# A change to a kernel

A Trainium2 kernel in raw Bass. Each change is traced through the code before it is run; then its result is given, and at the end why.

## The inputs

From the reference program:

~~~python
kernel_name = 'mk_xattn_seq_d4_seqx_r8_71b4a1'
~~~

The reference program's inputs, by name, type and shape:

~~~text
x: float32 [8, 256, 128]
ctx_512: float32 [8, 64, 64]
mask_BxSxS_ik0: int32 [8, 256, 256]
mask_Bx1xS2_if1: int32 [8, 1, 64]
L0_xattn_Wq: float32 [128, 128]
L0_xattn_Wk: float32 [128, 64]
L0_xattn_Wv: float32 [128, 64]
L0_xattn_Wo: float32 [128, 128]
L0_xattn_gate_w1: float32 [64, 192]
L0_xattn_gate_b1: float32 [64]
L0_xattn_gate_w2: float32 [1, 64]
L0_xattn_gate_b2: float32 [1]
L0_xattn_ent_w: float32 [1, 128]
L0_xattn_ent_b: float32 [1]
L0_xattn_ln_scale: float32 [128]
L0_xattn_ln_bias: float32 [128]
L0_xattn_mem_pos_embed: float32 [1, 64, 128]
L1_xattn_Wq: float32 [128, 128]
L1_xattn_bq: float32 [128]
L1_xattn_Wk: float32 [64, 128]
L1_xattn_bk: float32 [128]
L1_xattn_Wv: float32 [64, 128]
L1_xattn_bv: float32 [128]
L1_xattn_Wo: float32 [128, 128]
L1_xattn_bo: float32 [128]
L2_xattn_norm_g: float32 [128]
L2_xattn_norm_b: float32 [128]
L2_xattn_sa_kv: float32 [6, 128, 2048]
L2_xattn_sa_q: float32 [6, 128, 1024]
L2_xattn_sa_ow: float32 [6, 1024, 128]
L2_xattn_sa_ob: float32 [6, 128]
L2_xattn_ca_kv: float32 [6, 64, 2048]
L2_xattn_ca_q: float32 [6, 128, 1024]
L2_xattn_ca_ow: float32 [6, 1024, 128]
L2_xattn_ca_ob: float32 [6, 128]
L2_xattn_ff_w1: float32 [6, 128, 512]
L2_xattn_ff_b1: float32 [6, 512]
L2_xattn_ff_w2: float32 [6, 512, 128]
L2_xattn_ff_b2: float32 [6, 128]
L2_xattn_pre_g: float32 [6, 128]
L2_xattn_pre_b: float32 [6, 128]
L3_xattn_Wq: float32 [128, 128]
L3_xattn_bq: float32 [128]
L3_xattn_Wk: float32 [64, 128]
L3_xattn_bk: float32 [128]
L3_xattn_Wv: float32 [64, 128]
L3_xattn_bv: float32 [128]
L3_xattn_gamma: float32 [128]
L3_xattn_beta: float32 [128]
~~~

## The kernel

This version passes the check below. Parts that the changes do not touch are left out, as marked.

~~~python
from contextlib import ExitStack
import numpy as np
import concourse.bass as bass
from concourse import mybir
F32 = mybir.dt.float32
F32R = mybir.dt.float32r
BF16 = mybir.dt.bfloat16
I32 = mybir.dt.int32
ALU = mybir.AluOpType
ACT = mybir.ActivationFunctionType
AX = mybir.AxisListType
NB, SEQ, DM = 8, 256, 128
NCTX, DC = 64, 64
TOK = NB * SEQ
NT = TOK // 128
NLAYER, NH, HD, FF = 6, 16, 64, 512
NHP = NH // 2
CK = NB * NCTX
H0 = 16
NG, GT = 4, 4
GTOK = GT * 128
NEG = -float(2 ** 33)
BIG = 3.0e38
COLS = ["gate_b1", "gate_b2", "ent_b", "l1_bq", "l1_bk", "l1_bv", "l3_bq", "l3_bk", "norm_g", "norm_b"]
COL = {n: i for i, n in enumerate(COLS)}
PRE_G, PRE_B, FFB = len(COLS), len(COLS) + NLAYER, len(COLS) + 2 * NLAYER
NCOL = FFB + NLAYER * 4
ROWS = ["ln_scale", "ln_bias", "l1_bo"]
ROWS3 = ["l3_bv", "l3_gamma", "l3_beta"]
ROW = {n: i for r in (ROWS, ROWS3) for i, n in enumerate(r)}
# ... lines 31 to 34 left out
def offsets(parts):
    at, out = 0, {}
    for name, rows, n in parts:
# ... lines 38 to 40 left out
class Queues:
# ... lines 42 to 45 left out
    def put(self, engine, call, after=(), signal=True, by=1, sem=None):
        waits = []
        for s, v in flat(after):
            if v > self.waited[engine].get(s, 0):
                self.waited[engine][s] = v
                waits = [w for w in waits if w[0] != s] + [(s, v)]
        sem = sem or engine
        if signal:
            self.count[sem] = self.count.get(sem, 0) + by
        self.work[engine].append((waits, call, sem if signal else None, by))
        return (sem, self.count.get(sem, 0))
    def run(self, engine, handle, sems):
        for waits, call, sem, by in self.work[engine]:
# ... lines 59 to 61 left out
            if sem:
                ins.then_inc(sems[sem], by)
def flat(after):
    if isinstance(after, tuple) and len(after) == 2 and isinstance(after[0], str):
        return [after]
    out = []
    for a in after:
        out += flat(a)
    return out
class Ring:
    def __init__(self, views):
        self.views, self.at = views, 0
        self.freed, self.held = [[] for _ in views], [False] * len(views)
    def take(self):
        if all(self.held):
            raise ValueError("every buffer is held")
        while self.held[self.at]:
            self.at = (self.at + 1) % len(self.views)
        i = self.at
        self.held[i] = True
        self.at = (i + 1) % len(self.views)
        return i, self.views[i], self.freed[i]
    def free(self, i, after):
        self.freed[i], self.held[i] = flat(after), False
class Background:
    def __init__(self):
        self.chains = []
    def start(self, chain):
        self.chains.append(chain)
    def tick(self, times=1):
        for _ in range(times):
            for chain in list(self.chains):
                try:
# ... lines 95 to 100 stand in the diff
def decoder_kernel(nc, A, out):
    q = Queues(["pe", "act", "dve", "pool", "sp"])
    ctx = ExitStack()
    with ctx:
        def sb(name, shape, dt=F32):
            return ctx.enter_context(nc.sbuf_tensor(name, shape, dt))
        def mm(o, l, r, start=True, stop=True, after=(), signal=False):
            return q.put("pe", lambda e: e.matmul(o, l, r, start=start, stop=stop), after, signal)
        def mm3(o, l, r, after=(), signal=False, more=False):
            mm(o, l[0], r[0], True, False, after)
            mm(o, l[0], r[1], False, False)
            return mm(o, l[1], r[0], False, not more, (), signal)
        def tr(o, i, after=(), signal=False):
            return q.put("pe", lambda e: e.transpose(o, i, ident[:, :]), after, signal)
        def act(o, i, f=ACT.Copy, bias=0.0, scale=1.0, accum=None, after=()):
            if f == ACT.Copy:
                return q.put("act", lambda e: e.copy(o, i), after)
            if accum is None:
                return q.put("act", lambda e: e.activation(o, i, f, bias=bias, scale=scale), after)
            return q.put("act", lambda e: e.activation(o, i, f, bias=bias, scale=scale, accum_out=accum), after)
        def copy(eng, o, i, after=()):
            if eng == "act":
                return act(o, i, after=after)
            return q.put(eng, lambda e: e.tensor_copy(o, i), after)
        def tt(eng, o, a, b, op, after=()):
            return q.put(eng, lambda e: e.tensor_tensor(o, a, b, op), after)
        def ts(eng, o, a, s1, s2, op0, op1=None, after=()):
            if op1 is None:
                return q.put(eng, lambda e: e.tensor_scalar(o, a, s1, None, op0), after)
            return q.put(eng, lambda e: e.tensor_scalar(o, a, s1, s2, op0, op1), after)
        def stt(o, a, s, b, op0, op1, after=()):
            return q.put("dve", lambda e: e.scalar_tensor_tensor(out=o, in0=a, scalar=s, in1=b, op0=op0, op1=op1), after)
        def red(o, i, op, after=()):
            return q.put("dve", lambda e: e.tensor_reduce(o, i, AX.X, op), after)
        def recip(o, i, after=()):
            return q.put("dve", lambda e: e.reciprocal(o, i), after)
        def fill(eng, o, v, after=()):
            return q.put(eng, lambda e: e.memset(o, v), after)
        def load(o, i, group, after=()):
            return q.put("sp", lambda e: e.dma_start(o, i), after, by=16, sem="ld_" + group)
        def tables(after=()):
            q.put("act", lambda e: e.preload_act_table_set("natural_log_exp_and_others"), after, signal=False)
# ... lines 143 to 145 left out
        maskb = sb("maskb", [128, NT, SEQ], BF16)
        big_hi = sb("big_hi", [128, 8192], F32R)
        big_lo = sb("big_lo", [128, 8192], F32R)
        vals = sb("vals", [128, 8192])
        ag_hi = sb("ag_hi", [128, 2048], F32R)
        ag_lo = sb("ag_lo", [128, 2048], F32R)
        wv_hi = sb("wv_hi", [128, 1024], F32R)
        wv_lo = sb("wv_lo", [128, 1024], F32R)
        wo = sb("wo", [128, NHP, DM])
        stage = sb("stage", [128, 3072])
        uHH = sb("uHH", [128, CK + NCTX], F32R)
        uLL = sb("uLL", [128, CK + NCTX], F32R)
        mHH = sb("mHH", [128, CK], F32R)
        mLL = sb("mLL", [128, CK], F32R)
        work = sb("work", [128, 3, 1024])
        lnbuf = sb("lnbuf", [128, 2, 512])
        pt = sb("pt", [128, 2, 1024])
        ident = sb("ident", [128, 128])
        cols = sb("cols", [128, NCOL])
        rows = sb("rows", [128, len(ROWS), DM])
        lrows = sb("lrows", [128, 3, DM])
        rowscale = sb("rowscale", [128, NT])
        maskrow = sb("maskrow", [128, CK], BF16)
        ones = sb("ones", [128, 128], BF16)
        hmask = sb("hmask", [128, H0])
        st = sb("st", [128, 3, GT, 6])
        mv = sb("mv", [128, 3, GT, 2])
# ... lines 173 to 176 left out
        cmx = sb("cmx", [128, 4, 16])
        csum = sb("csum", [128, 4, 16])
        crec = sb("crec", [128, 4, 16])
        gate = sb("gate", [128, NT])
        rmask = sb("rmask", [128, NB])
        rinv = sb("rinv", [128, NB])
        psums = [ctx.enter_context(nc.psum_tensor(f"ps{i}", [128, 512], F32)) for i in range(8)]
        bank = Ring(psums)
        slot = Ring([work[:, i, :] for i in range(3)])
        lnslot = Ring([lnbuf[:, i, :] for i in range(2)])
        ptslot = Ring([pt[:, i, :] for i in range(2)])
        smslot = Ring(list(range(4)))
        csslot = Ring(list(range(4)))
        stslot = Ring(list(range(3)))
        vals_free = [[] for _ in range(4)]
        tn_free = [[] for _ in range(NG)]
        tn_ready = [None] * NG
        t_ready = [[] for _ in range(NT)]
        S = {}
        back = Background()
        def f(ap):
            return ap.bitcast(F32)
        def col(name):
            return cols[:, COL[name]:COL[name] + 1]
# ... lines 201 to 203 left out
        def split_sb(i, hi, lo, after, wr=()):
            a = act(hi, i, after=[after, wr])
            return [a, tt("pool", lo, i, f(hi), ALU.subtract, after=[a])]
        so, n_small = offsets(SMALL)
        so3, n_small3 = offsets(SMALL3)
        assert n_small <= 1536
        ctxT = stage[:, 2560:3072]
        wv_raw0 = stage[:, 1536:2560]
        def small(name, o=so):
            at, r, n = o[name]
            return stage[0:r, at:at + n]
        xT = vals[:, 0:TOK]
        kT0, v1 = vals[:, TOK:TOK + CK], vals[:, TOK + CK:TOK + 2 * CK]
        k1, vw = wo[:, 4:8, :], wo[:, 0:4, :]
        loaded_xT = load(xT, A["xT"], "xT")
# ... lines 219 to 221 left out
        loaded = load(hmask[:, :], A["hmask"], "in")
# ... lines 223 to 225 left out
        loaded_cols = load(cols[:, :], A["cols"], "cols")
        mi = lnbuf[:, 0, :].bitcast(I32)
        loaded_m2 = load(mi, A["mask2"].rearrange("(o k) -> o k", o=1).to_broadcast([128, CK]), "m2")
# ... lines 229 to 234 left out
        ones_set = fill("pool", ones[:, :], 1.0)
        entw = work[:, 0, 0:NB * NB].rearrange("p (b c) -> p b c", b=NB)
        entw_zero = fill("pool", entw, 0.0)
        mrow_zero = fill("pool", maskrow[:, :], 0.0)
        i, ps, freed = bank.take()
# ... lines 240 to 249 left out
        i, ps, freed = bank.take()
        for a in range(NB // 2):
            v1_read = mm(ps[:, DM * a:DM * a + DM], v1[:, 128 * a:128 * a + 128], small("wo1"), after=[freed, kv1_ready],
# ... lines 253 to 261 left out
        for b in range(NB):
            z2 = copy("dve", entw[:, b, b:b + 1], small("entw"), after=[entw_zero, loaded])
        i, ps, freed = bank.take()
        for b in range(NB):
            last = mm(ps[0:NB, 0:SEQ], entw[:, b, :], xT[:, SEQ * b:SEQ * b + SEQ], b == 0, b == NB - 1,
                      after=[freed, z2, loaded_xT], signal=(b == NB - 1))
        e_bank = i
        def entropy_gate(buf):
# ... lines 270 to 278 left out
            yield
            k = recip(e_s[:, 2:3], e_s[:, 1:2], after=[k])
            k = ts("dve", e_p, e_p, e_s[:, 2:3], None, ALU.mult, after=[k])
            k = ts("dve", e_l, e_p, 1e-9, None, ALU.add, after=[k])
            k = act(e_g, e_l, ACT.Ln, after=[k])
            yield
            k = tt("dve", e_g, e_g, e_p, ALU.mult, after=[k])
            k = red(e_s[:, 3:4], e_g, ALU.add, after=[k])
            k = ts("dve", e_s[:, 4:5], e_s[:, 3:4], -1.0, None, ALU.is_lt, after=[k])
            k = ts("dve", e_s[:, 8:16], ident[0:NB, 0:NB], e_s[:, 4:5], None, ALU.mult, after=[k, loaded_id])
            yield
            i, ps, freed = bank.take()
            k = mm(ps[:, 0:NB], e_1, e_s[:, 8:16], after=[freed, k, o8], signal=True)
# ... lines 292 to 297 stand in the diff
                       None, ALU.mult, after=[slot.freed[j], loaded])
                S["mh", c] = k
            return [S["mh", c] for c in range(len(heads))]
        def store_stack(ps, dst, m, after):
            a = act(dst, ps[:, :], after=[m, after])
            return tt("dve", dst[64:128, :], ps[64:128, :], f(dst[64:128, :]), ALU.subtract, after=[a])
        C_hi = big_hi[:, :].rearrange("p (b h k) -> p b h k", b=NB, h=NH)
        C_lo = big_lo[:, :].rearrange("p (b h k) -> p b h k", b=NB, h=NH)
# ... lines 306 to 311 stand in the diff
            j, WM, _ = slot.take()
            wm = masked_heads(j, WM, "wq0", range(8 * half, 8 * half + 8))
            for c in range(8):
                i, ps, freed = bank.take()
                m = mm(ps[:, :], WM[:, 128 * c:128 * c + 128], kT0, after=[freed, wm[c], kT0_ready], signal=True)
                k = split(ps[:, :].rearrange("p (b k) -> p b k", b=NB), C_hi[:, :, 8 * half + c, :],
# ... lines 318 to 325 stand in the diff
        for par in range(2):
            j, WM, _ = slot.take()
            wm = masked_heads(j, WM, "wo0T", range(par, 16, 2))
            for half in range(2):
                i, ps, freed = bank.take()
                for twice in range(2):
                    m = mm(ps[64 * twice:64 * twice + 64, :], small("wv0"), WM[:, 512 * half:512 * half + 512],
                           after=[freed, wm], signal=True)
                k = store_stack(ps, H_first[par][:, 512 * half:512 * half + 512], m, [])
                bank.free(i, k)
                h_ready.append(k)
            slot.free(j, m)
        back.tick()
        def self_weights(qT, kT, got, ag_free):
            ready = []
            for half in range(2):
                for par in range(2):
                    i, ps, freed = bank.take()
                    p = slice(64 * par, 64 * par + 64)
                    for c in range(4):
                        hp = 4 * half + c
                        m = mm(ps[:, 128 * c:128 * c + 128], kT[p, 128 * hp:128 * hp + 128], qT[p, 128 * hp:128 * hp + 128],
                               after=[freed, got], signal=(c == 3))
                    at = slice(1024 * half + 512 * par, 1024 * half + 512 * par + 512)
                    k = split(ps[:, :], ag_hi[:, at], ag_lo[:, at], [m, ag_free])
                    bank.free(i, k)
                    ready.append(k)
            S["A"] = ready
            return m
# ... lines 355 to 402 stand in the diff
                i, buf, freed = lnslot.take()
# ... lines 404 to 416 stand in the diff
                        i, ps, freed = bank.take()
                        r = H[par][:, 512 * half:512 * half + 512]
                        at = NCTX * ((b - par) % NB)
                        for n, part in enumerate((uHH, uLL)):
                            m = mm(ps[:, :], part[:, at:at + 2 * NCTX], r, n == 0, n == 1,
# ... lines 422 to 437 stand in the diff
                b = n // 2
                cs = slice(128 * n, 128 * n + 128)
                j, P, pfreed = slot.take()
                x, _, xfreed = csslot.take()
                subs = []
                for half in range(2):
                    i, ps, freed = bank.take()
                    hs = slice(8 * half, 8 * half + 8)
                    m = mm3(ps[:, :], (tn_hi[:, cs], tn_lo[:, cs]), (C_hi[:, b, hs, :], C_lo[:, b, hs, :]),
# ... lines 447 to 453 stand in the diff
                           cmx[:, x, hs].unsqueeze(2).to_broadcast([128, 8, NCTX]), ALU.subtract, after=[k, pfreed])
                    bank.free(i, k)
# ... lines 456 to 461 stand in the diff
                P3 = P.rearrange("p (h k) -> p h k", h=NH)
                k = red(csum[:, x, :], P3, ALU.add, after=[a])
                k = recip(crec[:, x, :], csum[:, x, :], after=[k])
                k = tt("pool", P3, P3, crec[:, x, :].unsqueeze(2).to_broadcast([128, NH, NCTX]), ALU.mult, after=[k])
                csslot.free(x, k)
                state[n] = [j, P, k]
            def turn(n):
                j, P, p_ready = state[n]
# ... lines 470 to 480 left out
            def output(n):
# ... lines 482 to 487 left out
                vals_free[n // GT] = [m]
                bank.free(i, finish(n, ps[:, 0:DM], m))
            for n in range(NT + 3):
                if 1 <= n <= NT:
                    normal(n - 1)
                if n < NT:
                    scores(n)
                back.tick()
                if n >= 3:
                    output(n - 3)
                    if (n - 3) % GT == GT - 1:
                        back.start(chain((n - 3) // GT))
# ... lines 500 to 505 stand in the diff
            for c, src in enumerate(srcs):
                k = q.put("dve", bn_call(st[:, x, c, :], src), [after[c], xfreed])
                if c == n // 2 - 1:
                    yield
            for c in range(n):
                k2 = q.put("dve", aggr_call(mv[:, x, c, :], st[:, x, c, :]), [k])
            v, y, w = ve[:, x, 0, 0:n], ve[:, x, 1, 0:n], ve[:, x, 2, 0:n]
            k = ts("dve", v, mv[:, x, 0:n, 1], eps, None, ALU.add, after=[k2])
            a = act(y, v, ACT.Ln, after=[k])
            a = act(y, y, ACT.Exp, scale=-0.5, after=[a])
            yield
            k = tt("dve", w, v, y, ALU.mult, after=[a])
            k = tt("dve", w, w, y, ALU.mult, after=[k])
            k = ts("dve", w, w, -0.5, 1.5, ALU.mult, ALU.add, after=[k])
            return x, tt("dve", mv[:, x, 0:n, 1], w, y, ALU.mult, after=[k])
        def load_bias(l, r, after):
            S["lrows", r] = load(lrows[:, r, :], A["lrows"][l, r:r + 1, :].to_broadcast([128, DM]), f"bias{r}", after)
        def layer_norm(g, gcol, bcol, l, r, keep=False):
            j, buf, jfreed = lnslot.take()
# ... lines 525 to 546 left out
            if keep:
                S["kept", g] = (j, buf, a)
            else:
                s = slice(GTOK * g, GTOK * g + GTOK)
                tn_ready[g] = split_sb(buf, tn_hi[:, s], tn_lo[:, s], a, tn_free[g])
                lnslot.free(j, tn_ready[g])
            yield
        norm = (col("norm_g"), col("norm_b"))
        def finish0(n, ps, m):
            if n % GT == 0:
                S["h"] = lnslot.take()
                S["h_done"] = []
# ... lines 559 to 565 stand in the diff
            return k
        def first_and_second(g):
            (j, buf, _), done = S["h_of", g]
            x, k = yield from statistics([buf[:, 128 * c:128 * c + 128] for c in range(GT)], 1e-5, [[k] for k in done])
            for c in range(GT):
                h = buf[:, 128 * c:128 * c + 128]
                kx = ts("dve", h, h, mv[:, x, c, 0:1], mv[:, x, c, 1:2], ALU.subtract, ALU.mult, after=[k])
            stslot.free(x, kx)
            h3 = buf.rearrange("p (n d) -> p n d", n=GT)
            k = tt("pool", h3, h3, rows[:, ROW["ln_scale"], :].unsqueeze(1).to_broadcast([128, GT, DM]), ALU.mult,
                   after=[kx, loaded_rows])
            k = tt("pool", h3, h3, rows[:, ROW["ln_bias"], :].unsqueeze(1).to_broadcast([128, GT, DM]), ALU.add, after=[k])
            yield
# ... lines 579 to 585 left out
            at = 2048 * g
            tT, q1 = vals[:, at:at + 512], vals[:, at + 512:at + 1024]
# ... lines 588 to 608 left out
            x, _, xfreed = csslot.take()
# ... lines 610 to 627 left out
            e = copy("act", tT, ps[:, :], after=[m])
            bank.free(i, e)
            yield
            i, ps, freed = bank.take()
            for c in range(GT):
                m = mm(ps[:, 128 * c:128 * c + 128], tT[:, 128 * c:128 * c + 128], vw[:, g, :],
                       after=[freed, e, vw_ready], signal=(c == GT - 1))
            vals_free[g] = [m]
            S["stage_read"] = m
            yield
            tv = t[:, GT * g:GT * g + GT, :]
            k = tt("dve", tv, ps[:, :].rearrange("p (n d) -> p n d", n=GT), tv, ALU.add, after=[m])
            bank.free(i, k)
# ... lines 641 to 651 stand in the diff
        V = vals[:, 0:4096].rearrange("p (n e) -> p n e", n=GT)
        oT = vals[:, 4096:8192].rearrange("p (b h k) -> p b h k", b=2, h=NHP)
        hT = vals[:, :].rearrange("p (g c k) -> p g c k", g=NG, c=4)
        w1, w2 = stage[:, 0:512], stage[:, 512:1024]
        def load_self(l, after):
            load(stage[:, 0:1024], A["wqT"][l], "self", after)
            load(stage[:, 1024:2048], A["wkT"][l], "self", after)
            return load(stage[:, 2048:3072], A["wv"][l], "self", after)
        def load_cross(l, after):
            load(stage[:, 0:1024], A["cqT"][l], "cross", after)
            load(stage[:, 1024:1536], A["ckT"][l], "cross", after)
            load(stage[:, 1536:2048], A["cvT"][l], "cross", after)
            return load(stage[:, 2048:3072], A["co"][l], "cross", after)
        def a_slice(h):
            hp, par = h // 2, h % 2
            at = 1024 * (hp // 4) + 512 * par + 128 * (hp % 4)
            return ag_hi[:, at:at + 128], ag_lo[:, at:at + 128]
        def w_project(g, hp, after):
            s = slice(GTOK * g, GTOK * g + GTOK)
            ready = []
# ... lines 672 to 692 left out
        def unit_scores(g, hp, b):
            j, P, pfreed = slot.take()
            x, _, xfreed = smslot.take()
            P4 = P.rearrange("p (a h k) -> p a h k", a=2, h=2)
            ex = []
            for a in range(2):
# ... lines 699 to 703 left out
                for h in range(2):
# ... lines 705 to 707 left out
                    ex.append(act(P4[:, a, h, :], P4[:, a, h, :], ACT.Exp, bias=nmx[:, x, c:c + 1], scale=-1.0,
                                  accum=den[:, x, c:c + 1], after=[k]))
# ... lines 710 to 765 left out
        def feed_forward(l, g):
# ... lines 767 to 776 left out
            lnslot.free(j, m)
            yield
            i, ps, freed = bank.take()
            for a in range(GT):
                for c in range(4):
                    m = mm(ps[:, 128 * a:128 * a + 128], hT[:, g, c, 128 * a:128 * a + 128], w2[:, 128 * c:128 * c + 128],
                           c == 0, c == 3, after=[freed, ev[c], S["w12"]], signal=(a == GT - 1 and c == 3))
            tv = t[:, GT * g:GT * g + GT, :]
            k = tt("dve", tv, ps[:, :].rearrange("p (n d) -> p n d", n=GT), tv, ALU.add,
                   after=[m, t_ready[GT * g:GT * g + GT]])
            bank.free(i, k)
            for n in range(GT * g, GT * g + GT):
# ... lines 789 to 804 stand in the diff
            v_free = [vals_free[0], vals_free[1]]
            w_project(0, 0, w_free[0])
            w_project(0, 1, w_free[1])
            scored, turned = {}, {}
# ... lines 809 to 824 stand in the diff
                    w_free[hp] = [S["scores_read"]]
                    S["tn_units", g] = S["scores_read"]
                    if g + 1 < NG:
                        w_project(g + 1, hp, w_free[hp])
                elif g == 0 and hp + 2 < NHP:
                    w_project(0, hp + 2, w_free[hp + 2])
# ... lines 831 to 833 left out
                if 2 <= s < 6 and g < NG:
                    v_project(g, 1, s - 2, [v_free, S["v_used", 1] if g else []])
                if 10 <= s < 14 and g + 1 < NG:
# ... lines 837 to 854 left out
            done = {}
            for what, lhs, rhs, dst in (("G", kT, qT, ag_hi), ("H", vT, co, ag_lo)):
                done[what] = []
                for par in range(2):
                    for half in range(2):
                        i, ps, freed = bank.take()
                        p = slice(64 * par, 64 * par + 64)
                        for c in range(4):
                            hp = 4 * half + c
                            for o in range(2):
                                m = mm(ps[64 * o:64 * o + 64, 128 * c:128 * c + 128], lhs[p, 64 * hp:64 * hp + 64],
                                       rhs[p, 128 * hp:128 * hp + 128], after=[freed, got_cross],
                                       signal=(c == 3 and o == 1))
                        at = slice(1024 * par + 512 * half, 1024 * par + 512 * half + 512)
                        k = store_stack(ps, dst[:, at], m, [S["A_read"]])
# ... lines 870 to 882 stand in the diff
                bank.free(i, k)
# ... lines 884 to 979 stand in the diff
        @block.tensor
        def _(e):
            q.run("pe", e, sems)
        @block.scalar
        def _(e):
            q.run("act", e, sems)
        @block.vector
        def _(e):
            q.run("dve", e, sems)
        @block.gpsimd
        def _(e):
            q.run("pool", e, sems)
        @block.sync
        def _(e):
            q.run("sp", e, sems)
# ... lines 995 to 1000 left out
def store_call(o, i):
    return lambda e: e.dma_start(o, i)
def layout(inputs):
# ... lines 1004 to 1006 left out
    def pack(parts, values):
        at, n = offsets(parts)
        a = np.zeros((128, n), np.float32)
        for name, rows, w in parts:
# ... lines 1011 to 1020 left out
    A = {
# ... lines 1022 to 1040 left out
    cols = np.zeros((128, NCOL), np.float32)
# ... lines 1042 to 1062 left out
~~~

## The check

Each version is built for the chip and then run in the instruction-level simulator with its race detector on. The run must end, and the outputs must be finite and agree with the reference within bounds. A version can fail by a data race, a semaphore race, a deadlock, NaN or inf, wrong values, a read of memory that it has not written, or a refusal by the build. The simulator fills memory that was never written with NaN and refuses most reads of bytes that still belong to an earlier tile.

## Change 1, to the kernel above

~~~diff
--- before.py
+++ after.py
@@ -95,6 +95,9 @@
                     next(chain)
                 except StopIteration:
                     self.chains.remove(chain)
+    def until(self, marks, mark):
+        while mark not in marks:
+            self.tick()
     def drain(self):
         while self.chains:
             self.tick()
@@ -292,6 +295,46 @@
             k = copy("dve", rmask[:, :], ps[:, 0:NB], after=[k])
             bank.free(i, k)
             S["rmask"] = ts("dve", rinv[:, :], rmask[:, :], -1.0, 1.0, ALU.mult, ALU.add, after=[k])
+        def output_gate(buf):
+            pooled, gbias = buf[0:64, 96:96 + NB], buf[0:64, 104:104 + NB]
+            k = red(pooled, ctxT[0:64, :].rearrange("c (b k) -> c b k", b=NB), ALU.add, after=[loaded])
+            k = ts("dve", pooled, pooled, 1.0 / NCTX, None, ALU.mult, after=[k])
+            i, ps, freed = bank.take()
+            k = mm(ps[0:64, 0:NB], small("g1p"), pooled, after=[freed, k], signal=True)
+            bias_set = ts("dve", gbias, ps[0:64, 0:NB], cols[0:64, COL["gate_b1"]:COL["gate_b1"] + 1], None, ALU.add,
+                          after=[k, loaded_cols])
+            bank.free(i, bias_set)
+            gi, gps, gfreed = bank.take()
+            j, silu = 1, lnbuf[0:64, 1, :]
+            read = []
+            for g in range(NG):
+                i, ps, freed = bank.take()
+                m = mm(ps[0:64, :], small("g1x"), xT[:, GTOK * g:GTOK * g + GTOK], after=[freed, loaded_xT], signal=True)
+                yield
+                h = []
+                for b in range(2):
+                    at = slice(SEQ * b, SEQ * b + SEQ)
+                    bb = gbias[:, 2 * g + b:2 * g + b + 1]
+                    a = act(silu[:, at], ps[0:64, at], ACT.Sigmoid, bias=bb, after=[m, bias_set, read])
+                    h.append(stt(silu[:, at], ps[0:64, at], bb, silu[:, at], ALU.add, ALU.mult, after=[a]))
+                bank.free(i, h)
+                yield
+                for n in range(GT):
+                    read = mm(gps[:, GT * g + n:GT * g + n + 1], silu[:, 128 * n:128 * n + 128], small("g2"),
+                              after=[h, gfreed], signal=(n == GT - 1))
+            S["gate"] = act(gate[:, :], gps[:, 0:NT], ACT.Sigmoid, bias=col("gate_b2"), after=[read])
+            bank.free(gi, S["gate"])
+            tables()
+            S["gate_in"] = [h, read]
+            yield
+            m01 = ts("dve", lnbuf[:, 1, :], mi, 0.0, None, ALU.not_equal, after=[loaded_m2, read])
+            S["mrow"] = ts("dve", maskrow[0:1, :], mi[0:1, :], 0.0, NEG, ALU.is_equal, ALU.mult,
+                           after=[loaded_m2, mrow_zero])
+            cm = tt("dve", lnbuf[:, 0, :], ctxT, lnbuf[:, 1, :], ALU.mult, after=[m01, S["mrow"], loaded])
+            yield
+            S["m_parts"] = split_sb(lnbuf[:, 0, :], mHH[:, :], mLL[:, :], cm)
+            lnslot.free(0, S["m_parts"])
+            lnslot.free(1, cm)
         def masked_heads(j, buf, src, heads):
             for c, h in enumerate(heads):
                 k = ts("pool" if c % 4 == 3 else "dve", buf[:, 128 * c:128 * c + 128], small(src), hmask[:, h:h + 1],
@@ -306,6 +349,7 @@
         Vp = vals[:, :].rearrange("p (b h d) -> p b h d", b=NB, h=NHP)
         j0, buf0, _ = slot.take()
         back.start(entropy_gate(buf0))
+        back.start(output_gate(buf0))
         back.tick()
         c_ready = []
         for half in range(2):
@@ -318,8 +362,8 @@
                           C_lo[:, :, 8 * half + c, :], [m])
                 bank.free(i, k)
                 c_ready = [k]
+                back.tick()
             slot.free(j, m)
-            back.tick()
         kT0_read = m
         h_ready = []
         H_first = (wv_hi, wv_lo)
@@ -355,48 +399,9 @@
         a_read = self_weights(pt[:, 0, :], pt[:, 1, :], got_a, [])
         ptslot.free(0, a_read)
         ptslot.free(1, a_read)
-        pooled, gbias = buf0[0:64, 96:96 + NB], buf0[0:64, 104:104 + NB]
-        k = red(pooled, ctxT[0:64, :].rearrange("c (b k) -> c b k", b=NB), ALU.add, after=[loaded])
-        k = ts("dve", pooled, pooled, 1.0 / NCTX, None, ALU.mult, after=[k])
-        i, ps, freed = bank.take()
-        k = mm(ps[0:64, 0:NB], small("g1p"), pooled, after=[freed, k], signal=True)
-        k = ts("dve", gbias, ps[0:64, 0:NB], cols[0:64, COL["gate_b1"]:COL["gate_b1"] + 1], None, ALU.add,
-               after=[k, loaded_cols])
-        bank.free(i, k)
-        gi, gps, gfreed = bank.take()
-        j, zs, jfreed = slot.take()
-        j2, sg, jfreed2 = slot.take()
-        gate_reads = []
-        for g in range(NG):
-            i, ps, freed = bank.take()
-            m = mm(ps[0:64, :], small("g1x"), xT[:, GTOK * g:GTOK * g + GTOK], after=[freed, loaded_xT], signal=True)
-            at = 512 * (g % 2)
-            for b in range(2):
-                za = ts("dve", zs[0:64, at + SEQ * b:at + SEQ * b + SEQ], ps[0:64, SEQ * b:SEQ * b + SEQ],
-                        gbias[:, 2 * g + b:2 * g + b + 1], None, ALU.add,
-                        after=[m, k, jfreed, gate_reads[g - 2] if g >= 2 else []])
-            bank.free(i, za)
-            z2, s2 = zs[0:64, at:at + GTOK], sg[0:64, at:at + GTOK]
-            a = act(s2, z2, ACT.Sigmoid, after=[za, jfreed2])
-            h = tt("dve", z2, z2, s2, ALU.mult, after=[a])
-            for n in range(GT):
-                last_g = mm(gps[:, GT * g + n:GT * g + n + 1], z2[:, 128 * n:128 * n + 128], small("g2"),
-                            after=[h, gfreed], signal=(n == GT - 1))
-            gate_reads.append(last_g)
-        gate_ready = act(gate[:, :], gps[:, 0:NT], ACT.Sigmoid, bias=col("gate_b2"), after=[last_g])
-        tables()
-        bank.free(gi, gate_ready)
-        slot.free(j, last_g)
-        slot.free(j2, h)
         back.drain()
-        slot.free(j0, [za, S["rmask"]])
-        xT_read = [last_g, last, flat(tn_ready), kT0_read, v1_read]
-        m01 = ts("dve", lnbuf[:, 1, :], mi, 0.0, None, ALU.not_equal, after=[loaded_m2])
-        mrow = ts("dve", maskrow[0:1, :], mi[0:1, :], 0.0, NEG, ALU.is_equal, ALU.mult, after=[loaded_m2, mrow_zero])
-        cm = tt("dve", lnbuf[:, 0, :], ctxT, lnbuf[:, 1, :], ALU.mult, after=[m01, mrow, loaded])
-        m_parts = split_sb(lnbuf[:, 0, :], mHH[:, :], mLL[:, :], cm)
-        lnslot.free(0, m_parts)
-        lnslot.free(1, cm)
+        slot.free(j0, [S["gate_in"], S["rmask"]])
+        xT_read = [S["gate_in"], last, flat(tn_ready), kT0_read, v1_read]
         def self_mask():
             mask_v = A["mask"].rearrange("(n p) k -> p n k", p=128)
             for n in range(0, NT, 2):
@@ -404,13 +409,12 @@
                 raw = buf.bitcast(I32).rearrange("p (n k) -> p n k", n=2)
                 ld = load(raw, mask_v[:, n:n + 2, :], f"mask{i}", after=freed)
                 yield
-                k = ts("dve", maskb[:, n:n + 2, :], raw, 0.0, NEG, ALU.is_equal, ALU.mult, after=[ld])
+                k = ts("pool", maskb[:, n:n + 2, :], raw, 0.0, NEG, ALU.is_equal, ALU.mult, after=[ld])
                 lnslot.free(i, k)
                 k = red(rowscale[:, n:n + 2], maskb[:, n:n + 2, :], ALU.max, after=[k])
                 S["mask"] = ts("dve", rowscale[:, n:n + 2], rowscale[:, n:n + 2], 0.0, -0.125, ALU.is_equal, ALU.mult,
                                after=[k])
-        def values_through(H, after, free_of):
-            ready = {}
+        def values_through(H, after, free, ready):
             for b in range(NB):
                 for par in range(2):
                     for half in range(2):
@@ -422,16 +426,17 @@
                                    after=[freed, after, u_parts], signal=(n == 1))
                         p = slice(64 * par, 64 * par + 64)
                         e = copy("act" if half else "dve", Vp[p, b, 4 * half:4 * half + 4, :],
-                                 ps[p, :].rearrange("p (h d) -> p h d", h=4), after=[m, free_of(b)])
+                                 ps[p, :].rearrange("p (h d) -> p h d", h=4), after=[m, free])
                         bank.free(i, e)
                         ready.setdefault(b, []).append(e)
-                if b % 2:
-                    back.tick()
+                yield
             S["H_read"] = m
-            return ready
+        def first_values(ready):
+            yield from values_through(H_first, h_ready, xT_read, ready)
+            S["Wv"] = split_sb(wv_raw0, wv_hi[:, :], wv_lo[:, :], ("ld_wv0", 16), S["H_read"])
         back.start(self_mask())
-        v_ready = values_through(H_first, h_ready, lambda b: xT_read)
-        S["Wv"] = split_sb(wv_raw0, wv_hi[:, :], wv_lo[:, :], ("ld_wv0", 16), S["H_read"])
+        v_ready = {}
+        back.start(first_values(v_ready))
         def cross_tiles(scale, c_ready, v_ready, masked, finish, chain):
             state = {}
             def scores(n):
@@ -447,7 +452,7 @@
                             after=[freed, c_ready, tn_ready[n // GT]], signal=not masked, more=masked)
                     if masked:
                         mr = maskrow[:, NCTX * b:NCTX * b + NCTX].unsqueeze(1).to_broadcast([128, 8, NCTX])
-                        m = mm(ps[:, :], ones[:, :], mr, False, True, after=[mrow, ones_set], signal=True)
+                        m = mm(ps[:, :], ones[:, :], mr, False, True, after=[S["mrow"], ones_set], signal=True)
                     v = ps[:, :].rearrange("p (h k) -> p h k", h=8)
                     k = red(cmx[:, x, hs], v, ALU.max, after=[m, xfreed])
                     k = tt("dve", P[:, 512 * half:512 * half + 512].rearrange("p (h k) -> p h k", h=8), v,
@@ -456,6 +461,9 @@
                     subs.append(k)
                 tn_free[n // GT] = [m]
                 S["c_used"] = m
+                state[n] = [j, P, x, subs]
+            def exponents(n):
+                j, P, x, subs = state[n]
                 state[n] = [j, P, x, act(P, P, ACT.Exp, scale=scale, after=[subs])]
             def normal(n):
                 j, P, x, a = state[n]
@@ -500,6 +508,8 @@
                 if 2 <= n < NT + 2:
                     turn(n - 2)
                 back.tick()
+                if n < NT:
+                    exponents(n)
         def statistics(srcs, eps, after):
             x, _, xfreed = stslot.take()
             n = len(srcs)
@@ -559,7 +569,7 @@
             _, buf, freed = S["h"]
             c = n % GT
             k = stt(buf[:, 128 * c:128 * c + 128], ps, gate[:, n:n + 1], t[:, n, :], ALU.mult, ALU.add,
-                    after=[m, freed, gate_ready, t_ready[n]])
+                    after=[m, freed, S["gate"], t_ready[n]])
             S["h_done"].append(k)
             if c == GT - 1:
                 S["h_of", n // GT] = (S["h"], S["h_done"])
@@ -641,11 +651,11 @@
             k = tt("pool", tv, tv, rows[:, ROW["l1_bo"], :].unsqueeze(1).to_broadcast([128, GT, DM]), ALU.add, after=[k])
             for c in range(GT):
                 t_ready[GT * g + c] = [k]
+            S["over", 0, g] = True
             yield
             yield from layer_norm(g, *norm, 0, 0)
         for r in range(3):
             load_bias(0, r, [])
-        back.drain()
         cross_tiles(float(DM // H0) ** -0.5, c_ready, v_ready, False, finish0, first_and_second)
         w_hi = big_hi[:, :].rearrange("p (c b h k) -> p c b h k", c=NHP, b=2, h=2)
         w_lo = big_lo[:, :].rearrange("p (c b h k) -> p c b h k", c=NHP, b=2, h=2)
@@ -789,16 +799,90 @@
                 t_ready[n] = [k]
             vals_free[g] = [m]
             S["stage_read"] = m
-            yield
+            S["over", l + 1, g] = True
+            yield
+        ctx3 = stage[0:64, 1536:1536 + CK]
+        stores = []
+        out_v = out.rearrange("(n p) d -> p n d", p=128)
+        def small3(name):
+            at, r, n = so3[name]
+            return stage[0:r, 1024 + at:1024 + at + n]
+        def last_block(g):
+            got, room = S["last_in"], vals_free[g]
+            at = 2048 * g
+            tT, qT3 = vals[:, at:at + 512], vals[:, at + 512:at + 1024]
+            w3, kT3, v3 = vals[:, at + 1024:at + 1280], vals[:, at + 1280:at + 1408], vals[:, at + 1408:at + 1536]
+            c3 = ctx3[:, 128 * g:128 * g + 128]
+            i, ps, freed = bank.take()
+            mm(ps[:, 0:128], small3("wk3"), c3, after=[freed, got])
+            m = mm(ps[:, 128:256], c3, small3("wv3"), signal=True)
+            k3_ready = ts("dve", kT3, ps[:, 0:128], col("l3_bk"), None, ALU.add, after=[m, room])
+            v3_ready = tt("dve", v3, ps[:, 128:256], rows[:, ROW["l3_bv"], :], ALU.add, after=[m, room])
+            bank.free(i, v3_ready)
+            i, ps, freed = bank.take()
+            for c in range(GT):
+                m = tr(ps[:, 128 * c:128 * c + 128], t[:, GT * g + c, :], after=[freed, t_ready[GT * g + c]],
+                       signal=(c == GT - 1))
+            e = copy("act", tT, ps[:, :], after=[m, room])
+            bank.free(i, e)
+            yield
+            i, ps, freed = bank.take()
+            m = mm(ps[:, :], small3("wq3"), tT, after=[freed, e, got], signal=True)
+            q_ready = act(qT3, ps[:, :], ACT.Identity, bias=col("l3_bq"), after=[m])
+            bank.free(i, q_ready)
+            yield
+            i, ps, freed = bank.take()
+            for c in range(2):
+                m = mm(ps[64 * c:64 * c + 64, 0:SEQ], kT3[:, NCTX * c:NCTX * c + NCTX], qT3[:, SEQ * c:SEQ * c + SEQ],
+                       after=[freed, q_ready, k3_ready], signal=(c == 1))
+            x, _, xfreed = csslot.take()
+            k = red(cmx[:, x, 0:1], ps[:, 0:SEQ], ALU.max, after=[m, xfreed])
+            k = ts("dve", cmx[:, x, 1:2], cmx[:, x, 0:1], -float(DM) ** -0.5, None, ALU.mult, after=[k])
+            e = act(w3, ps[:, 0:SEQ], ACT.Exp, bias=cmx[:, x, 1:2], scale=float(DM) ** -0.5,
+                    accum=csum[:, x, 0:1], after=[k])
+            bank.free(i, e)
+            yield
+            k = recip(crec[:, x, 0:1], csum[:, x, 0:1], after=[e])
+            k = ts("dve", v3, v3, crec[:, x, 0:1], None, ALU.mult, after=[k, v3_ready])
+            csslot.free(x, k)
+            yield
+            i, ps, freed = bank.take()
+            i2, ps2, freed2 = bank.take()
+            for c in range(GT):
+                p = slice(64 * (c // 2), 64 * (c // 2) + 64)
+                o = (ps if c < 2 else ps2)[:, DM * (c % 2):DM * (c % 2) + DM]
+                m = mm(o, w3[p, 128 * (c % 2):128 * (c % 2) + 128], v3[p, :], after=[freed, freed2, k, e],
+                       signal=(c % 2 == 1))
+            yield
+            j, buf, jfreed = lnslot.take()
+            b3 = buf.rearrange("p (n d) -> p n d", n=GT)
+            for c, o in enumerate((ps, ps2)):
+                r = tt("dve", b3[:, 2 * c:2 * c + 2, :], o[:, 0:256].rearrange("p (n d) -> p n d", n=2),
+                       t[:, GT * g + 2 * c:GT * g + 2 * c + 2, :], ALU.add, after=[m, jfreed, t_ready[GT * g]])
+            bank.free(i, r)
+            bank.free(i2, r)
+            x, k = yield from statistics([buf[:, DM * c:DM * c + DM] for c in range(GT)], 1e-6, [[r]] * GT)
+            for c in range(GT):
+                h = buf[:, DM * c:DM * c + DM]
+                kx = ts("dve", h, h, mv[:, x, c, 0:1], mv[:, x, c, 1:2], ALU.subtract, ALU.mult, after=[k])
+            stslot.free(x, kx)
+            k = tt("dve", b3, b3, rows[:, ROW["l3_gamma"], :].unsqueeze(1).to_broadcast([128, GT, DM]), ALU.mult,
+                   after=[kx])
+            k = tt("dve", b3, b3, rows[:, ROW["l3_beta"], :].unsqueeze(1).to_broadcast([128, GT, DM]), ALU.add, after=[k])
+            s = q.put("sp", store_call(out_v[:, GT * g:GT * g + GT, :], b3), [k], by=16, sem=f"store{g}")
+            lnslot.free(j, s)
+            stores.append(s)
         def after_cross(l):
             def chain(g):
                 yield from layer_norm(g, cols[:, PRE_G + l:PRE_G + l + 1], cols[:, PRE_B + l:PRE_B + l + 1], l, 2, True)
                 yield from feed_forward(l, g)
                 if l + 1 < NLAYER:
                     yield from layer_norm(g, *norm, l + 1, 0)
+                else:
+                    yield from last_block(g)
             return chain
         w_free = {hp: [S["c_used"]] for hp in range(NHP)}
-        staged = [S["Wv"], S["rmask"], c_ready, v1_read, xT_read]
+        staged = [S["rmask"], c_ready, v1_read, xT_read]
         units = [(g, hp, b) for g in range(NG) for hp in range(NHP) for b in range(2)]
         wo_read = []
         for l in range(NLAYER):
@@ -809,16 +893,18 @@
             for n in range(len(units) + 3):
                 g, hp, b = units[n] if n < len(units) else (NG, 0, 0)
                 s = n % 16
+                if n < 3:
+                    back.tick(2)
                 if g < NG:
                     scored[n] = unit_scores(g, hp, b)
                 if n >= 1 and n - 1 in scored:
                     scored[n - 1] = unit_normal(scored[n - 1])
                 if n == 3:
-                    back.drain()
+                    back.until(S, ("over", l, NG - 1))
                     S["Wo"] = load(wo[:, :, :], A["wo"][l].rearrange("p (c d) -> p c d", c=NHP), "wo",
                                    [S["stage_read"], wo_read])
                     S["oT_free", 0], S["oT_free", 1] = vals_free[2], vals_free[3]
-                    got_cross = load_cross(l, [staged, S["stage_read"]])
+                    got_cross = load_cross(l, [staged, S["Wv"], S["stage_read"]])
                 if n >= 3:
                     unit_values(*units[n - 3], turned.pop(n - 3))
                 if g < NG and b == 1:
@@ -870,13 +956,12 @@
                         bank.free(i, k)
                         done[what].append(k)
                 back.tick()
-            if l + 1 < NLAYER:
-                got = load_self(l + 1, m)
+            got = load_self(l + 1, m) if l + 1 < NLAYER else [m]
             for h in range(NH):
                 par, hp = h % 2, h // 2
                 i, ps, freed = bank.take()
                 G = ag_hi[:, 1024 * par + 128 * hp:1024 * par + 128 * hp + 128]
-                mm(ps[:, :], G, mHH[:, :], True, False, after=[freed, done["G"], m_parts])
+                mm(ps[:, :], G, mHH[:, :], True, False, after=[freed, done["G"], S["m_parts"]])
                 m = mm(ps[:, :], G, mLL[:, :], False, True, signal=True)
                 v = ps[:, :].rearrange("p (b k) -> p b k", b=NB)
                 k = split(v, C_hi[:, :, h, :], C_lo[:, :, h, :], [m, list(w_free.values())])
@@ -884,96 +969,25 @@
                 c_ready = [k]
                 if h % 4 == 3:
                     back.tick()
-            v_ready = values_through((ag_lo[:, 0:1024], ag_lo[:, 1024:2048]), done["H"], lambda b: self_read)
-            staged = [S["H_read"]]
-            if l + 1 < NLAYER:
-                staged = [self_weights(stage[:, 0:1024], stage[:, 1024:2048], got, [S["H_read"]])]
-                S["Wv"] = split_sb(stage[:, 2048:3072], wv_hi[:, :], wv_lo[:, :], got, S["wv_read"])
-            load(w1, A["w1"][l], "w12", staged)
-            S["w12"] = load(w2, A["w2"][l], "w12", staged)
+            v_ready = {}
+            def values_and_weights(l, v_ready, after, free, got):
+                yield from values_through((ag_lo[:, 0:1024], ag_lo[:, 1024:2048]), after, free, v_ready)
+                staged = [S["H_read"]]
+                if l + 1 < NLAYER:
+                    staged = [self_weights(stage[:, 0:1024], stage[:, 1024:2048], got, [S["H_read"]])]
+                    yield
+                    S["Wv"] = split_sb(stage[:, 2048:3072], wv_hi[:, :], wv_lo[:, :], got, S["wv_read"])
+                load(w1, A["w1"][l], "w12", staged)
+                S["w12"] = load(w2, A["w2"][l], "w12", staged)
+                if l + 1 == NLAYER:
+                    load(ctx3, A["ctxT"], "last", got)
+                    load(rows[:, :, :], A["rows3"].rearrange("(o r) d -> o r d", o=1).to_broadcast([128, len(ROWS3), DM]),
+                         "last")
+                    S["last_in"] = load(stage[:, 1024:1024 + n_small3], A["small3"], "last", got)
+            back.start(values_and_weights(l, v_ready, done["H"], self_read, got))
             cross_tiles(0.125, c_ready, v_ready, True, finish2, after_cross(l))
             w_free = {hp: [S["c_used"]] for hp in range(NHP)}
-            staged = S["Wv"]
-        back.drain()
-        staged = [staged, S["stage_read"]]
-        load(rows[:, :, :], A["rows3"].rearrange("(o r) d -> o r d", o=1).to_broadcast([128, len(ROWS3), DM]), "last")
-        load(ctxT[0:64, :], A["ctxT"], "last", staged)
-        got = load(stage[:, 0:n_small3], A["small3"], "last", staged)
-        qT3, tT, kT3 = vals[:, 0:TOK], vals[:, TOK:2 * TOK], vals[:, 3 * TOK:3 * TOK + CK]
-        v3 = vals[:, 3 * TOK + CK:3 * TOK + 2 * CK].rearrange("p (a d) -> p a d", a=NB // 2)
-        wT = vals[:, 2 * TOK:2 * TOK + 4 * SEQ].rearrange("p (a k) -> p a k", a=NB // 2)
-        i, ps, freed = bank.take()
-        m = mm(ps[:, :], small("wk3", so3), ctxT[0:64, :], after=[freed, got], signal=True)
-        k3_ready = act(kT3, ps[:, :], ACT.Identity, bias=col("l3_bk"), after=[m, vals_free])
-        bank.free(i, k3_ready)
-        i, ps, freed = bank.take()
-        for a in range(NB // 2):
-            m = mm(ps[:, DM * a:DM * a + DM], ctxT[0:64, 128 * a:128 * a + 128], small("wv3", so3), after=[freed, got],
-                   signal=(a == NB // 2 - 1))
-        v3_ready = tt("dve", v3, ps[:, :].rearrange("p (a d) -> p a d", a=NB // 2),
-                      rows[:, ROW["l3_bv"], :].unsqueeze(1).to_broadcast([128, NB // 2, DM]), ALU.add,
-                      after=[m, vals_free, got])
-        bank.free(i, v3_ready)
-        stores = []
-        out_v = out.rearrange("(n p) d -> p n d", p=128)
-        def last_block(a):
-            i, ps, freed = bank.take()
-            for c in range(GT):
-                m = tr(ps[:, 128 * c:128 * c + 128], t[:, GT * a + c, :], after=[freed, t_ready[GT * a + c]],
-                       signal=(c == GT - 1))
-            s = slice(GTOK * a, GTOK * a + GTOK)
-            e = copy("act", tT[:, s], ps[:, :], after=[m, vals_free])
-            bank.free(i, e)
-            yield
-            i, ps, freed = bank.take()
-            m = mm(ps[:, :], small("wq3", so3), tT[:, s], after=[freed, e, got], signal=True)
-            q_ready = act(qT3[:, s], ps[:, :], ACT.Identity, bias=col("l3_bq"), after=[m])
-            bank.free(i, q_ready)
-            yield
-            i, ps, freed = bank.take()
-            for c in range(2):
-                b = 2 * a + c
-                m = mm(ps[64 * c:64 * c + 64, 0:SEQ], kT3[:, NCTX * b:NCTX * b + NCTX], qT3[:, SEQ * b:SEQ * b + SEQ],
-                       after=[freed, q_ready, k3_ready], signal=(c == 1))
-            x, _, xfreed = csslot.take()
-            k = red(cmx[:, x, 0:1], ps[:, 0:SEQ], ALU.max, after=[m, xfreed])
-            k = ts("dve", cmx[:, x, 1:2], cmx[:, x, 0:1], -float(DM) ** -0.5, None, ALU.mult, after=[k])
-            e = act(wT[:, a, :], ps[:, 0:SEQ], ACT.Exp, bias=cmx[:, x, 1:2], scale=float(DM) ** -0.5,
-                    accum=csum[:, x, 0:1], after=[k, vals_free])
-            bank.free(i, e)
-            yield
-            k = recip(crec[:, x, 0:1], csum[:, x, 0:1], after=[e])
-            k = ts("dve", v3[:, a, :], v3[:, a, :], crec[:, x, 0:1], None, ALU.mult, after=[k, v3_ready])
-            csslot.free(x, k)
-            yield
-            i, ps, freed = bank.take()
-            i2, ps2, freed2 = bank.take()
-            for c in range(GT):
-                p = slice(64 * (c // 2), 64 * (c // 2) + 64)
-                o = (ps if c < 2 else ps2)[:, DM * (c % 2):DM * (c % 2) + DM]
-                m = mm(o, wT[p, a, 128 * (c % 2):128 * (c % 2) + 128], v3[p, a, :], after=[freed, freed2, k, e],
-                       signal=(c % 2 == 1))
-            yield
-            j, buf, jfreed = lnslot.take()
-            b3 = buf.rearrange("p (n d) -> p n d", n=GT)
-            for c, o in enumerate((ps, ps2)):
-                r = tt("dve", b3[:, 2 * c:2 * c + 2, :], o[:, 0:256].rearrange("p (n d) -> p n d", n=2),
-                       t[:, GT * a + 2 * c:GT * a + 2 * c + 2, :], ALU.add, after=[m, jfreed, t_ready[GT * a]])
-            bank.free(i, r)
-            bank.free(i2, r)
-            x, k = yield from statistics([buf[:, DM * c:DM * c + DM] for c in range(GT)], 1e-6, [[r]] * GT)
-            for c in range(GT):
-                h = buf[:, DM * c:DM * c + DM]
-                kx = ts("dve", h, h, mv[:, x, c, 0:1], mv[:, x, c, 1:2], ALU.subtract, ALU.mult, after=[k])
-            stslot.free(x, kx)
-            k = tt("dve", b3, b3, rows[:, ROW["l3_gamma"], :].unsqueeze(1).to_broadcast([128, GT, DM]), ALU.mult, after=[kx])
-            k = tt("dve", b3, b3, rows[:, ROW["l3_beta"], :].unsqueeze(1).to_broadcast([128, GT, DM]), ALU.add, after=[k])
-            s = q.put("sp", store_call(out_v[:, GT * a:GT * a + GT, :], b3), [k], by=16, sem=f"store{a}")
-            lnslot.free(j, s)
-            stores.append(s)
-        for a in range(NG):
-            back.start(last_block(a))
-            back.tick(3)
+            staged = []
         back.drain()
         sems = {n: ctx.enter_context(nc.semaphore("s_" + n)) for n in q.count}
         block = ctx.enter_context(nc.Block())
~~~

### Trace

1. Hunks in order.
 - `Background.until`: ticks until a mark is in a dict.
 - `output_gate`: a chain on `buf0[0:64, 96:112]`, `lnbuf[0:64, 1, :]`, bank `gi` and one more bank per group. It also builds `maskrow`, `mHH` and `mLL`.
 - `back.start(output_gate(buf0))`, and a tick moved inside the eight-trip `c` loop.
 - The inline gate is removed; `j0` is freed on `S["gate_in"]`.
 - `self_mask`: the compare moves to pool.
 - `values_through` and `first_values` become chains.
 - `cross_tiles`: `exponents` is split from `scores`; `S["mrow"]` and `S["gate"]` replace locals.
 - `S["over", ...]` marks; a drain before the first `cross_tiles` is removed.
 - `last_block` becomes per group, in `vals[2048g..]`, with stage regions at 1024 and 1536.
 - Unit loop: `back.tick(2)` for n < 3, and `until` in place of the drain.
 - `got` on the last layer, `values_and_weights`, and the old tail removed.

2. `output_gate` scratch. `pooled` is at 96:104 and `gbias` at 104:112 of `work[:, 0]`; `entw` holds 0:64. The removed code used the same columns. The columns of `e_s` and `e_p` are in left-out lines. Both operands are written before use: `pooled` by `red`, `gbias` by `bias_set`. `act` waits for `bias_set`, and `stt` waits for `act`.

3. `silu` reuse. At g=0 `read` is `[]`, so the two ACTs wait for m and `bias_set`. Each `stt` overwrites its half after its ACT. Four matmuls wait for h and the last signals `read`. At g=1 the ACTs wait for that `read`, and g=3 ends the same way. `m01` writes `lnbuf[:, 1, :]` after the last `read`. `cm` writes `lnbuf[:, 0, :]`, where `mi` lives, after `m01` and `S["mrow"]`, the two readers of `mi`. `back.drain()` completes emission before `self_mask` takes an lnslot, and the slots are freed on `S["m_parts"]` and cm. This closes.

4. Do two engines meet in one PSUM bank here? At b=0 ACT reads `ps[0:64, 0:256]`, then DVE's `stt` reads the same columns `after=[a]`. At b=1 ACT waits for `[m, bias_set, read]`, not for the first `stt`. ACT's read of columns 256:512 and DVE's read of 0:256 are therefore unordered in one bank, quadrants 0 and 1. The Trainium skill's PSUM page states that ScalarE-read with VectorE-read in one bank and quadrant raises `PSUM_COLLISION` on the chip, disjoint columns included. The two are reads of different bytes, so an ordinary memory race between them does not exist; whether the check's detector counts two reads as a bank conflict is not shown. This remains open as a risk.

5. Operands of the `stt`: in0 in PSUM, in1 in SBUF, scalar a [64,1] SBUF column. One PSUM tensor input is legal. The pool `ts` in `self_mask` touches SBUF only, and `masked_heads` already sends a `ts` to pool; the skill does not speak against the compare there.

6. Banks: `gi` is held, plus one across a yield and one in the main code. That is far below eight.

7. lnslots with `self_mask` now running inside `cross_tiles`. Each resume frees one slot and takes the next, so nine resumes finish it. Two ticks per n put the ninth at n=4. `finish0(0)` runs at n=3 and takes the second slot: two held of two. The tick later at n=3 frees before taking. The first `chain(0)` starts at n=6, after `self_mask` has ended. This closes.

8. `values_through` as a chain. `v_ready[0]` is filled at the first tick, n=0; `output(0)` is at n=3 and by then b=0..6 exist. The chain gains two b per n while outputs use half a b per n. `S["Wv"]` and `S["H_read"]` are set after the eighth b, before the unit loop. Arguments `l, v_ready, done["H"], self_read, got` are passed, so later rebinding of m or l does not leak in. `S["w12"]` is set at about resume ten, while `chain(0)` only starts at n=6 after 13 ticks. So `feed_forward` sees the new value.

9. Weight staging. `self_weights` writes `ag_hi` and `ag_lo` after `S["H_read"]`, which is later on the PE queue than the G matmuls. w1 and w2 go into stage 0:1024 after the self-weight matmul. The next `load_cross` waits for `S["Wv"]` (reader of 2048:3072) and `S["stage_read"]`. Moving `S["Wv"]` from `staged` to that call loses no wait.

10. `until(S, ("over", l, NG - 1))`. Layer 0 marks come from `first_and_second`, layer l+1 from `feed_forward`, both after their `stage_read` and `vals_free` updates. So `wo`, `oT_free` and `load_cross` get current keys. Is group 3's `layer_norm` emitted before `w_project(3, ...)`? What is left of it at n=3 resumes only on later ticks, and those, if any, lie in left-out lines of the unit loop. `w_project(3, hp)` is emitted during g=2, n from 33, so there is ample room if the loop ticks; the printed lines neither show nor deny it.

11. `exponents` runs at the end of trip n, and `normal(n)` at trip n+1. The state tuple is extended in time and `S["mrow"]` exists since the drain.

12. `last_block`. `got = [m]` is a list holding the last G/H matmul, so the loads into 1024 and 1536 follow the reads of the cross weights. wk3, wv3 and wq3 at 128 columns each would end at 1408, below `ctx3` at 1536. `S["last_in"]` is the full 48 of three loads and PE waits for it; the DVE reads of `rows` follow PE. `rows` was last read by layer 0's pool work, and SP has since waited for later results. Group g's `vals` ranges end at +1536, within 2048, after `vals_free[g]`. Banks i and i2 are both read by DVE only.

13. lnslots there: chains start eight ticks apart. With roughly five ticks of `layer_norm` and four of `feed_forward`, `last_block` takes its slot near tick 14 and frees it near 17; the next chain holds one near 9 to 15, and the one after from 17. About two are held at once, though left-out yields decide the exact count.

14. SP order: every wait names an increment emitted earlier, apart from `("ld_wv0", 16)`, whose load is among the left-out lines; no cycle appears.

15. Weighing. No certain fault emerges. The ranked risks are the ACT/DVE reads of one bank in step 4, then the tick question in step 10, then slot counts. The riskiest new access is the reuse of `lnbuf[:, 1, :]` as `silu`, closed by `after=[m, bias_set, read]`. The forecast is a pass, with the bank reads as the main doubt.

Verdict before the run: it passes the check (chance of passing: 66 in 100).

### Result

The version failed with a data race.

~~~text
PsumBankConflict: PSUM bank conflict (core 0): DVE READ(ps7) and the earlier Activation READ(ps7) both use PSUM bank 7, partitions 0-31, and nothing orders them: the earlier instruction is Activation instruction #14 and engine DVE is only synchronized with Activation instructions through #13.
Prior Instruction I-17616 : ACT Activation out=[dt.float32@lnbuf_set+768:[[1024, 64], [1, 256]]] in=[dt.float32@ps7_set+256:[[512, 64], [1, 256]], dt.float32@work_set+105:[[3072, 64], [1, 1]], 1, 0] func=ActivationFunctionType.Sigmoid  update:S[s_act]++1
Current Instruction I-25303 : DVE TensorScalarPtr wait:S[s_act]>=13 out=[dt.float32@lnbuf_set+512:[[1024, 64], [1, 256]]] in=[dt.float32@ps7_set:[[512, 64], [1, 256]], dt.float32@work_set+104:[[3072, 64], [1, 1]], dt.float32@lnbuf_set+512:[[1024, 64], [1, 256]]] op0=AluOpType.add reverse0=False op1=AluOpType.mult reverse1=False apply_transpose=False is_tensor_scalar_addr=False is_scalar_tensor_tensor=True is_tensor_tensor_scan=False negate_second_output=False  update:S[s_dve]++1
~~~

## Trying a fix

Step 4 found it. Activation #14 is the b=1 Sigmoid reading `ps7_set+256`; the DVE read of `ps7_set` is the b=0 `stt`, waiting only for `s_act` 13. A repair must order that pair: the second ACT waits for the first `stt`, held in `h`.

~~~diff
--- before.py
+++ after.py
@@ -316,5 +316,5 @@
                     at = slice(SEQ * b, SEQ * b + SEQ)
                     bb = gbias[:, 2 * g + b:2 * g + b + 1]
-                    a = act(silu[:, at], ps[0:64, at], ACT.Sigmoid, bias=bb, after=[m, bias_set, read])
+                    a = act(silu[:, at], ps[0:64, at], ACT.Sigmoid, bias=bb, after=[m, bias_set, read, h])
                     h.append(stt(silu[:, at], ps[0:64, at], bb, silu[:, at], ALU.add, ALU.mult, after=[a]))
                 bank.free(i, h)
~~~

At b=0 `h` is empty; at b=1 it names the first `stt`, so the four reads of each bank alternate ACT, DVE, ACT, DVE in a fixed order. The added wait names an earlier increment, so it closes no cycle and uses no new buffer. The matmul that reuses the bank still follows `bank.free(i, h)`. The remaining doubt is a later fault that the early stop hid, in `last_block` or the chains with left-out lines. Chance of passing: 77 in 100.

The patched version passed the check.

The run confirms that the added wait orders the two reads and that no later fault showed in the check; the patched version was not run on a chip. The patch cures the fault. It gives up only the overlap of the b=1 activation with the b=0 `stt`, which share a bank and may not overlap; later ACT work queues behind that wait. No other printed place needs the same mending.

## Why change 1 failed

The rule is in the Trainium skill's PSUM page: two different engines that use one bank and quadrant at the same time collide, reads against reads and disjoint columns included, so the pair needs an order in one direction or the other. Before the change only DVE read this bank, and the Sigmoid read its copy in SBUF. A chip would be harmed too if the reads overlap: the page measures mostly wrong data for colliding reads.

The trace in hindsight. Step 4 found the exact pair, then left it open because "whether the check's detector counts two reads as a bank conflict is not shown". The check's list names a data race and does not say whether a PSUM bank conflict counts as one, so that doubt had a ground. The unordered pair itself was certain from `after=[a]` and `after=[m, bias_set, read]`, and the skill counts such reads as a collision when they overlap. So "No certain fault emerges" in step 15 is false: the unordered pair is a fault whatever the detector reports, and step 15 should have forecast a failure on it, not a pass with a doubt.

Step 3 closes the reuse of `silu` correctly, but step 15 named that as the riskiest new access. The doubts in steps 10 and 13, on ticks and lnslots, apply to the patched version as well, since the patch leaves those lines alone; that version passed.

To carry over. When a change makes two of TensorE, ScalarE and VectorE use one PSUM bank, check every cross-engine pair of accesses for an order, through a direct wait or a chain of waits; disjoint columns and read-only access do not excuse an unordered pair in the same quadrant.
